# A change to a kernel

A Trainium2 kernel in raw Bass. Each change is traced through the code before it is run; then its result is given, and at the end why.

## The inputs

From the reference program:

~~~python
kernel_name = 'mk_flamingo_gated_d2_seqx_r8_cc2f31'
~~~

The reference program's inputs, by name, type and shape:

~~~text
x: float32 [4, 256, 256]
ctx_512: float32 [4, 256, 64]
g_xattn: float32 [2]
g_ffn: float32 [2]
L0_xattn_Wq: float32 [64, 64]
L0_xattn_Wk: float32 [64, 64]
L0_xattn_gamma_raw: float32 []
L0_ffn_gate_weight: float32 [8, 256]
L0_ffn_gate_up_weights: float32 [8, 352, 256]
L0_ffn_down_weights: float32 [8, 256, 176]
L0_ffn_shared_gate_up: float32 [704, 256]
L0_ffn_shared_down: float32 [256, 352]
L1_xattn_Wq: float32 [2048, 256]
L1_xattn_w_kc_q: float32 [16, 128, 192]
L1_xattn_w_kc_kv: float32 [16, 128, 64]
L1_xattn_W_qr: float32 [16, 192, 64]
L1_xattn_W_kr: float32 [16, 64, 64]
L1_xattn_Wo: float32 [256, 2048]
L1_ffn_gate_w: float32 [256, 16]
L1_ffn_expert_bias: float32 [16]
L1_ffn_shared_gate_w: float32 [256, 128]
L1_ffn_shared_up_w: float32 [256, 128]
L1_ffn_shared_down_w: float32 [128, 256]
L1_ffn_experts_gate_up: float32 [16, 256, 256]
L1_ffn_experts_down: float32 [16, 128, 256]
~~~

## The kernel

This version passes the check below. Parts that the changes do not touch are left out, as marked.

~~~python
from contextlib import ExitStack
import numpy as np
import concourse.bass as bass
from concourse import mybir
F32 = mybir.dt.float32
F32R = mybir.dt.float32r
U32 = mybir.dt.uint32
I32 = mybir.dt.int32
BF16 = mybir.dt.bfloat16
ALU = mybir.AluOpType
ACT = mybir.ActivationFunctionType
AX_X = mybir.AxisListType.X
P = 128
B, S, D = 4, 256, 256
T = B * S
NT = T // P
KD = D // P
NCH = T // 512
C = 64
TOPK = int(S * 0.3)
# ... lines 21 to 29 left out
CELL = 2 * 2 * P + D
# ... lines 31 to 36 left out
H, KH, CQ, R = 16, 128, 192, 64
NPAIR = H // 2
JT = 2 * CQ // P
WC = 2 * 2 * P + D
PW = 2 * D + 2 * CQ + 2 * C + 2 * D
PR = 2 * 2 * CQ + 2 * C
GOFF = KD * 2 * CQ
FOFF = GOFF + 2 * JT * C
FW = FOFF + D
NEG = -3.0e38
def build(nc, a, out):
    with ExitStack() as ctx:
# ... lines 49 to 54 left out
        bank = [ctx.enter_context(nc.psum_tensor(f"bank{i}", [P, 512], F32)) for i in range(8)]
        x = sb("x", [P, NT, D])
        xn = sb("xn", [P, NT, D])
# ... lines 58 to 72 left out
        kv = sb("kv", [P, NT, 2 * C])
# ... lines 74 to 92 left out
        blank = sb("blank", [P, D])
# ... lines 94 to 104 left out
        with ExitStack() as st:
            def lsb(name, shape, dt=F32):
                return st.enter_context(nc.sbuf_tensor(name, shape, dt))
            wqk = lsb("wqk", [C, 2, C])
            trigk = lsb("trigk", [P, 2, 2, C])
            kvc = lsb("kvc", [P, NT, C])
            kvs = lsb("kvs", [P, NT, C])
            ctxT = lsb("ctxT", [C, T])
            bmat = lsb("bmat", [C, C])
            pT = lsb("pT", [C, T])
            sim = lsb("sim", [P, NT, S])
            sig = lsb("sig", [P, NT, S])
            adj = lsb("adj", [P, NT, S])
            left = lsb("left", [P, NT, S])
            tri_raw = lsb("route_tri_raw", [P, 2 * P])
            best = lsb("best", [P, NT, 8])
            pw = [lsb(f"pair_w{i}", [P, PW]) for i in range(2)]
            pr = [lsb(f"pair_r{i}", [R, PR]) for i in range(2)]
        with ExitStack() as st:
            def lsb(name, shape, dt=F32):
                return st.enter_context(nc.sbuf_tensor(name, shape, dt))
            cosq = lsb("cosq", [P, JT, S])
            sinq = lsb("sinq", [P, JT, S])
# ... lines 128 to 134 stand in the diff
            den = lsb("den", [P, 2, 2])
# ... lines 136 to 143 stand in the diff
            cells = lsb("moe_w", [P, E1 * CELL])
            cst = lsb("route_const", [P, NCST])
            ohs = lsb("one_hots", [P, NT, 2, E1])
            chosen = lsb("chosen", [P, NT, E1], BF16)
            wts = lsb("pick_weight", [P, NT, 2])
            wsum = lsb("pick_weight_sum", [P, NT])
            cmp_n = lsb("route_cmp", [P, E1, 8])
            nblk = lsb("route_nblk", [P, E1])
            umul = lsb("route_umul", [P, E1, E1])
            base = lsb("route_base", [P, E1])
            off = lsb("route_off", [P, E1])
            capv = lsb("route_capv", [P, NT, E1])
            slotv = lsb("route_slotv", [P, NT, E1])
            smul = lsb("route_smul", [P, NT, 2, E1])
            slot_u = lsb("route_slot_at", [P, 2 * NT], U32)
            slot_of = lsb("route_slot", [P, 2 * NT])
            reach = lsb("route_reach", [P, 2 * NT, NBLK + 1])
            in_blk = lsb("route_in_blk", [P, 2 * NT, NBLK])
            blk_val = lsb("route_blk_val", [P, 2 * NT, 2, NBLK], BF16)
# ... lines 163 to 176 left out
            xg = [lsb(f"moe_x{i}", [P, D]) for i in range(NGB)]
# ... lines 178 to 181 left out
            ysb = [lsb(f"moe_y{i}", [P, D]) for i in range(NYB)]
            yback = [xn, lsb("moe_back", [P, NT, D])]
        xn2 = nc.dram_tensor("xn_slots", (E1 * T, D), F32, kind="Internal").ap()
        y2 = nc.dram_tensor("y_rows", (2 * T, D), F32, kind="Internal").ap()
        folds = nc.dram_tensor("folds", (NPAIR, P, FW), F32, kind="Internal").ap()
        class Seq:
            def __init__(self, eng, name):
                self.eng, self.sem, self.n = eng, sem(name), 0
            def did(self, ins):
                self.n += 1
                ins.then_inc(self.sem, 1)
            def wait(self):
                self.eng.wait_ge(self.sem, self.n)
            def link(self, ins):
                self.did(ins)
# ... lines 197 to 204 left out
        s_kv, s_kvT, s_ksh, s_ksl = sems("kv", "roped", "transposed", "h_ready", "l_ready")
# ... lines 206 to 215 left out
        s_q, s_cs, s_rp, s_qh, s_ql = sems(
            "q", "done", "cos_sin_ready", "rope_done", "stack_h_ready",
            "stack_l_ready")
        s_sc, s_nm, s_ex, s_rd, s_tr, s_ev = sems(
            "softmax", "scores_done", "max_ready", "exp_ready", "inverse_sum_ready",
            "probs_transposed", "probsT_ready")
        s_pn = [sem(f"softmax_probs{h}_ready") for h in range(2)]
        s_av, s_c, s_y, s_xa = sems(
            "values", "done", "ready", "projected", "added")
# ... lines 225 to 235 left out
        class Norm:
# ... lines 237 to 253 left out
            def scale(self, dve, seq):
# ... lines 255 to 261 left out
                for t in range(4 * self.hf, 4 * self.hf + 4):
                    ins = nc.vector.tensor_scalar(xn[:, t, :], x[:, t, :], mv[:, t, 0:1], rstd[:, t:t + 1],
                                                  ALU.subtract, ALU.mult)
                    if t % 2:
                        ins.then_inc(self.ln, 1)
            def views(self, g):
                t0 = 4 * self.hf + 2 * g
                cols = slice(t0 * P, (t0 + 2) * P)
                return bank[self.banks[g]][:].rearrange("p (k n) -> p k n", k=KD), xT_h[:, :, cols], xT_l[:, :, cols]
# ... lines 271 to 280 left out
            def act_high(self, act):
                for g in range(2):
                    b, h, _ = self.views(g)
                    act.wait_ge(self.tr, 2 * self.i + g + 1)
                    nc.scalar.activation(h, b, ACT.Copy).then_inc(self.h, 1)
            def low(self, dve):
                for g in range(2):
                    b, h, lo = self.views(g)
                    dve.wait_ge(self.h, 2 * self.i + g + 1)
                    nc.vector.tensor_tensor(lo, b, h, ALU.subtract).then_inc(self.l, 1)
# ... lines 291 to 301 left out
        class Router:
# ... lines 303 to 308 left out
            def pe_logits(self, pe):
                self.norm.pe_whole(pe)
                pe.wait_ge(s_rgl, 1)
                ne, cols = self.ne, slice(self.hf * 512, (self.hf + 1) * 512)
                parts = [(xh, rh, k) for xh, rh in ((xT_h, rg_h), (xT_h, rg_l), (xT_l, rg_h)) for k in range(KD)]
                for m, (xh, rh, k) in enumerate(parts):
                    last = nc.tensor.matmul(bank[self.tbank][0:ne, :], rh[:, self.layer, k, 0:ne], xh[:, k, cols],
                                            start=(m == 0), stop=(m == len(parts) - 1))
                last.then_inc(self.lT, 1)
            def act_logits(self, act):
                act.wait_ge(self.lT, self.hf + 1)
                nc.scalar.activation(lgT[0:self.ne, :], bank[self.tbank][0:self.ne, :],
                                     ACT.Copy).then_inc(self.lTc, 1)
# ... lines 322 to 346 left out
        def route0_shift(r, dve, seq):
# ... lines 348 to 350 left out
            nc.vector.tensor_tensor(sel[:, ts, 0:E0], r.lg, wide(rmax[:, ts], E0), ALU.subtract).then_inc(r.shift, 1)
# ... lines 352 to 373 left out
        def comb_act(r, act):
            act.wait_ge(r.cT, r.hf + 1)
            nc.scalar.activation(combT[:, r.hf * 512:(r.hf + 1) * 512], bank[r.cbank][0:E0, :],
                                 ACT.Copy).then_inc(r.cTc, 1)
        def rows_act(r, act):
            act.wait_ge(r.row, r.hf + 1)
            nc.scalar.activation(rows[:, r.hf * 512:(r.hf + 1) * 512], bank[6][:], ACT.Copy).then_inc(r.rowc, 1)
# ... lines 381 to 405 left out
        def rank_pe(pe, hf):
            pe.wait_ge(s_chosen, hf + 1)
            ps, t0 = ranks[hf], 4 * hf
            nc.tensor.matmul(ps[:, 0:4, :], tri[:, 0:P], chosen[:, t0:t0 + 4, :], start=True, stop=False,
                             skip_group_check=True)
            for t in range(t0):
                nc.tensor.matmul(ps[:, 0:5, :], tri[:, P:2 * P], chosen[:, t:t + 1, :].broadcast_to([P, 5, E1]),
                                 start=False, stop=False, skip_group_check=True)
            for t in range(3 + hf):
                last = nc.tensor.matmul(ps[:, t + 1:4 + hf, :], tri[:, P:2 * P],
                                        chosen[:, t0 + t:t0 + t + 1, :].broadcast_to([P, 3 + hf - t, E1]),
                                        start=False, stop=(t == 2 + hf), skip_group_check=True)
# ... lines 418 to 449 left out
        def owners(seq):
# ... lines 451 to 460 left out
            seq.link(nc.vector.tensor_tensor(first_of[:], g, first_of[:], ALU.subtract))
# ... lines 462 to 468 left out
        def place(dve, seq):
            seq.link(nc.vector.scalar_tensor_tensor(out=off[:], in0=base[:], scalar=float(P),
                                                    in1=cst[:, C_CAP:C_CAP + E1], op0=ALU.mult, op1=ALU.subtract))
# ... lines 472 to 480 left out
            seq.link(nc.vector.tensor_tensor(in_blk[:], reach[:, :, 0:NBLK], reach[:, :, 1:NBLK + 1],
                                             ALU.subtract))
# ... lines 483 to 510 left out
        class Ffn:
# ... lines 512 to 521 left out
            def run(self, eng, body, hooks):
                for c in range(2 * self.n - 1):
                    first, count = self.loops[c // self.n]
                    at = c % self.n - first
                    if at <= 0 or at >= count:
                        if c in hooks:
                            hooks[c]()
                    if at == 0 and count:
# ... lines 530 to 532 left out
                    elif at < 0 or at >= count:
# ... lines 534 to 542 left out
            def low_gateup(self, pool, st):
                b = st.b
                pool.wait_ge(self.wgh, st.k + 1)
                nc.gpsimd.tensor_tensor(wt_l[b][:, 0:GU], raw[b][:, 0:GU], wt_h[b][:, 0:GU],
                                        ALU.subtract).then_inc(self.wgl, 1)
            def low_down(self, pool, st):
                b = st.b
                pool.wait_ge(self.wdh, st.k + 1)
                nc.gpsimd.tensor_tensor(wt_l[b][:, GU:WC], raw[b][:, GU:WC], wt_h[b][:, GU:WC],
                                        ALU.subtract).then_inc(self.wdl, 1)
            def split_gateup(self, act, st):
                act.wait_ge(self.raw_g[st.b], st.loads * 16)
                nc.scalar.activation(wt_h[st.b][:, 0:GU], raw[st.b][:, 0:GU], ACT.Copy).then_inc(self.wgh, 1)
            def split_down(self, act, st):
                act.wait_ge(self.raw_d[st.b], st.loads * 16)
                nc.scalar.activation(wt_h[st.b][:, GU:WC], raw[st.b][:, GU:WC], ACT.Copy).then_inc(self.wdh, 1)
# ... lines 559 to 561 left out
            def act_high(self, act, st):
                act.wait_ge(self.hid, st.k + 1)
                nc.scalar.activation(hid_h[st.b][:], hid[st.b][:], ACT.Copy).then_inc(self.hh, 1)
# ... lines 565 to 580 left out
            def low(self, eng, vec, st):
                eng.wait_ge(self.hh, st.k + 1)
                vec.tensor_tensor(hid_l[st.b][:], hid[st.b][:], hid_h[st.b][:],
                                        ALU.subtract).then_inc(self.hl, 1)
            def add(self, dve, st):
                dve.wait_ge(self.down, st.k + 1)
                for t in range(4):
                    last = nc.vector.scalar_tensor_tensor(
                        out=x[:, 4 * st.hf + t, :], in0=bank[4 + t // 2][:, (t % 2) * D:(t % 2 + 1) * D],
# ... lines 590 to 598 left out
            def gateup(self, pe, st):
                for wp, xps in ((wt_h, (xT_h, xT_l)), (wt_l, (xT_h,))):
                    pe.wait_ge(self.wgh if wp is wt_h else self.wgl, st.k + 1)
                    for g in range(2):
                        for xp in xps:
                            for kt in range(KD):
                                last = nc.tensor.matmul(
                                    bank[2 * st.b + g][:], wp[st.b][:, (2 * kt + g) * P:(2 * kt + g + 1) * P],
                                    xp[:, kt, st.hf * 512:(st.hf + 1) * 512],
                                    start=(wp is wt_h and xp is xT_h and kt == 0),
                                    stop=(wp is wt_l and kt == KD - 1))
                last.then_inc(self.gu, 1)
            def clear_sum(self, pe, hf):
                if hf:
                    pe.wait_ge(self.acc, hf)
                for j in range(2):
                    nc.tensor.matmul(bank[4 + j][:], zero[:, 0:P], zero[:], start=True, stop=False,
                                     skip_group_check=True)
            def pe_down(self, pe, st):
# ... lines 618 to 620 left out
                for hp, wps in ((hid_h, (wt_h, wt_l)), (hid_l, (wt_h,))):
                    pe.wait_ge(self.hh if hp is hid_h else self.hl, st.k + 1)
                    for t in range(4):
                        for wp in wps:
                            last = nc.tensor.matmul(bank[4 + t // 2][:, (t % 2) * D:(t % 2 + 1) * D],
                                                    hp[st.b][:, t * P:(t + 1) * P], wp[st.b][:, GU:WC],
                                                    start=(self.layer == 1 and t % 2 == 0 and hp is hid_h
                                                           and wp is wt_h),
                                                    stop=(hp is hid_l), skip_group_check=True)
# ... lines 630 to 701 left out
        class Step:
            def __init__(self, n, c, ii=None):
                self.n, self.c, self.ii = n, c, ii
                self.loop = ii is not None
# ... lines 706 to 712 left out
        class Blocks:
# ... lines 714 to 732 left out
            def values(self, eng, at, b, top):
                n = min(4, NBLK - b)
                _, got = nc.values_load_multi_w_load_instructions(
                    at[0:1, b:b + n], engines=[eng], min_val=0, max_val=top,
                    skip_runtime_bounds_check_because="the value is held under its limit by the minimum before it")
                return {b + i: v for i, v in enumerate(got)}
            def prog_sp(self, sp):
                sp.wait_ge(s_owner, 1)
                row = {}
                for b in range(NBLK):
                    if b % 4 == 0:
                        row.update(self.values(mybir.EngineType.SP, row_at, b, E1 * T - P))
# ... lines 745 to 772 left out
            def down(self, pe, b, cell):
# ... lines 774 to 776 left out
                nc.tensor.matmul(bank[6 + b % 2][:, 0:D], hmT[b % 2][:], cells[:, bass.ds(cell + GU, D)],
                                 start=True, stop=True).then_inc(s_mdn, 1)
            def prog_pe(self, pe):
                pe.wait_ge(s_cell, 16)
                pe.wait_ge(s_owner, 1)
                cell = self.values(mybir.EngineType.PE, cell_at, 0, (E1 - 1) * CELL)
                self.turn(pe, 0)
                self.turn(pe, 1)
                for b in range(NBLK + 2):
# ... lines 786 to 791 left out
                    if b % 4 == 3 and b + 1 < NBLK:
                        cell.update(self.values(mybir.EngineType.PE, cell_at, b + 1, (E1 - 1) * CELL))
                    if b + 2 < NBLK:
                        self.turn(pe, b + 2)
            def act_turned(self, act, b):
# ... lines 797 to 799 left out
                nc.scalar.activation(xgT[b % 2][:], bank[b % 2][:, 0:KD * P].rearrange("p (k n) -> p k n", k=KD),
                                     ACT.Copy).then_inc(s_mx, 1)
# ... lines 802 to 806 left out
            def act_y(self, act, b):
# ... lines 808 to 810 left out
                nc.scalar.activation(ysb[b % NYB][:], bank[6 + b % 2][:, 0:D], ACT.Copy).then_inc(s_my, 1)
# ... lines 812 to 863 left out
        blocks = Blocks()
        ffn0 = Ffn(0, N0, ((0, 0), (0, 0)))
        ffn1 = Ffn(1, 1, ())
        ffn0_first, ffn1_first, ffn1_second = Step(N0, 0), Step(1, 0), Step(1, 1)
        s_top, s_rep = sems("topk", "eight_found", "eight_taken")
        kth, rounds = (TOPK - 1) % 8, (TOPK + 7) // 8
        HN = NT // 2
        def wq_of(b, h, k):
            return pw[b][:, h * D + k * P:h * D + (k + 1) * P]
        def wkq_of(b, h):
            return pw[b][:, 2 * D + h * CQ:2 * D + (h + 1) * CQ]
        def wkv_of(b, h):
            o = 2 * D + 2 * CQ + h * C
            return pw[b][:, o:o + C]
        def wo_of(b, h):
            o = 2 * D + 2 * CQ + 2 * C + h * D
            return pw[b][:, o:o + D]
        def m_of(w, k, j):
            return w[:, k * 2 * CQ + j * P:k * 2 * CQ + (j + 1) * P]
# ... lines 883 to 897 stand in the diff
                self.softmax, self.rest, self.q, self.more = softmax, rest, q, more
            def unit(self, n, lag):
# ... lines 900 to 908 stand in the diff
                return (FIRST_COS_AT if self.first else COS_AT).get(n) if self.q else None
# ... lines 910 to 924 stand in the diff
                return self.q and n == F_AT and not self.first
        def run_laps(slot, eng, first, last):
            for n in range(NU):
                if n in first:
                    first[n]()
                slot(n, Lap(0, 0, 1, first=True, softmax=False, rest=False))
            for n in range(NU):
                slot(n, Lap(1, 1, 1, rest=False))
            with eng.Fori(0, (NPAIR - 4) // 2) as ii:
                for h in range(2):
                    for n in range(NU):
                        slot(n, Lap(ii * 2 + (2 + h), h, ii + 2))
            for i in (NPAIR - 2, NPAIR - 1):
                for n in range(NU):
                    slot(n, Lap(i, i % 2, i // 2 + 1, more=i < NPAIR - 1))
            for n in range(NU):
                slot(n, Lap(NPAIR, 0, None, q=False, more=False))
            for n in range(LAST_SLOTS):
                if n in last:
                    last[n]()
                slot(n, Lap(NPAIR + 1, 1, None, q=False, more=False, softmax=False))
        with nc.Block() as block:
            @block.sync
            def _(sp):
# ... lines 949 to 953 left out
                def load_pair(i):
                    pair = (i + 2) % NPAIR
# ... lines 956 to 966 left out
                for i in range(NPAIR - 2):
# ... lines 968 to 976 left out
                def load_attention():
                    sp.wait_ge(s_upd, B)
                    for b in range(2):
                        sp.wait_ge(s_stored[b], 16 * (NPAIR // 2 - 1))
# ... lines 981 to 987 left out
                def clear_slots(i):
                    sp.dma_start(xn2.rearrange("(c p n) d -> c p n d", c=CLEARS, p=P)[i],
                                 blank[:].unsqueeze(1).broadcast_to([P, E1 * T // P // CLEARS, D])).then_inc(s_clr, 16)
                sp.wait_ge(s_zz, 2)
                for i in range(NPAIR - 2, CLEARS):
                    clear_slots(i)
                with sp.Fori(0, (NPAIR - 2) // 2) as ii:
                    for b in range(2):
# ... lines 996 to 998 left out
                        sp.wait_ge(s_rp, ii * (4 * JT) + 2 * JT * (b + 1))
                        load_rope_folds(ii * 2 + (b + 2), b)
                        clear_slots(ii * 2 + b)
                sp.wait_ge(s_rp, NPAIR * 2 * JT)
# ... lines 1003 to 1007 left out
            def _(pool):
# ... lines 1009 to 1019 left out
                nc.gpsimd.tensor_tensor(rg_l[:], rg_raw[:], rg_h[:], ALU.subtract).then_inc(s_rgl, 1)
# ... lines 1021 to 1023 left out
                def low_part(i, b, m):
                    cols = slice(m * WSTEP, (m + 1) * WSTEP)
                    pool.wait_ge(s_wh, i * WPARTS + (m + 1))
                    nc.gpsimd.tensor_tensor(w_l[b][:, cols], w_raw[b][:, cols], w_h[b][:, cols],
                                            ALU.subtract).then_inc(s_wl, 1)
                def slot(n, lap):
                    m = lap.weights(n)
                    if m is not None:
                        low_part(lap.i + 1, 1 - lap.b, m)
# ... lines 1033 to 1041 left out
            def _(pe):
                def fold(i):
# ... lines 1044 to 1054 left out
                    for g in range(2 * JT):
# ... lines 1056 to 1058 left out
                    for h in range(2):
                        last = nc.tensor.matmul(bank[7][h * C:(h + 1) * C, D:2 * D], wkv_of(b, h),
                                                wo_of(b, h), start=True, stop=True, skip_group_check=True)
                    last.then_inc(s_f, 1)
                def add_transposed(b, bk):
                    pe.wait_ge(s_adj, b + 1)
                    for m in range(4):
                        c, r = m // 2, m % 2
                        nc.tensor.matmul(bank[bk][:, c * S + r * P:c * S + (r + 1) * P],
                                         adj[:, 2 * b + r, c * P:(c + 1) * P], ident[:],
                                         start=(m == 0), stop=False, is_transpose=True,
                                         skip_group_check=True)
                    nc.tensor.matmul(bank[bk][:], ident[:], adj[:, 2 * b:2 * b + 2, :],
                                     start=False, stop=True, skip_group_check=True).then_inc(s_adjT, 1)
# ... lines 1073 to 1087 left out
                def similarity(g):
                    for t in (2 * g, 2 * g + 1):
# ... lines 1090 to 1092 left out
                        last = nc.tensor.matmul(bank[5 + g % 2][:, (t % 2) * S:(t % 2 + 1) * S],
                                                pT[:, t * P:(t + 1) * P], ctxT[:, g * S:(g + 1) * S],
# ... lines 1095 to 1099 left out
                for t in range(NT):
                    last = nc.tensor.matmul(bank[t // 4][:, (t % 4) * P:(t % 4 + 1) * P], kv[:, t, :],
# ... lines 1102 to 1122 left out
                pe.wait_ge(s_fcp, 4 * (NPAIR - 1) + KD)
                def first_comb():
                    pe.wait_ge(s_fcp, 4 * NPAIR)
# ... lines 1126 to 1129 left out
                def q_step(i, b, n, bk=None):
                    c, j = n // JT, J_OF[n % JT]
                    bk = n % 2 if bk is None else bk
# ... lines 1133 to 1144 left out
                def rope_step(i, b, loads, c):
                    if c == 0:
                        pe.wait_ge(s_g[b], loads * 16)
                    if not ((isinstance(i, int) and i == 0) and c == 0):
                        pe.wait_ge(s_ql, i * 2 + c)
                    whole = [c * JT + m for m in range(JT) if J_OF[m] != 1]
                    mixed = [c * JT + m for m in range(JT) if J_OF[m] == 1][0]
                    for w in range(2):
                        pe.wait_ge(s_cs, i * 12 + (2 * whole[1] + w + 1))
                        for h, n in enumerate(whole):
                            nc.tensor.matmul(bank[2][h * C:(h + 1) * C, :], g_of(w_raw[b], 4 * h + w),
                                             qr[n][:, w, :], start=(w == 0), stop=False, skip_group_check=True)
                    pe.wait_ge(s_cs, i * 12 + (2 * mixed + 2))
                    for h in range(2):
                        last = nc.tensor.matmul(bank[2][h * C:(h + 1) * C, :], g_of(w_raw[b], 2 + h),
                                                qr[mixed][:, h, :], start=False, stop=True, skip_group_check=True)
                    last.then_inc(s_rp, JT)
                def scores(j, jb, u):
                    if u % 4 == 0:
                        pe.wait_ge(s_ql, j * 2 + (u // 4 + 1))
                    if u >= 2 or not (isinstance(j, int) and j == 0):
                        pe.wait_ge(s_ex, j * 8 + (u - 1))
                    keys = slice((u // 2) * S, (u // 2 + 1) * S)
                    for h in range(2):
                        o = bank[4 + u % 2][:, h * S:(h + 1) * S]
                        q = qs[jb][h][:, u * P:(u + 1) * P]
                        nc.tensor.matmul(o, q, ks_h[:, keys], start=True, stop=False)
                        last = nc.tensor.matmul(o, q, ks_l[:, keys], start=False, stop=True)
                    last.then_inc(s_sc, 1)
                def transpose_probs(j, u):
                    pe.wait_ge(s_pn[0], j * 8 + (u + 1))
                    pe.wait_ge(s_pn[1], j * 8 + (u + 1))
                    pe.wait_ge(s_ev, j * 8 + (u + 1))
                    for h in range(2):
                        for k in range(2):
                            last = nc.tensor.matmul(bank[6][:, (2 * h + k) * P:(2 * h + k + 1) * P],
# ... lines 1181 to 1206 stand in the diff
                    if unit:
# ... lines 1208 to 1223 stand in the diff
                    n_att[0].pe_whole(pe)
                    q_step(0, 0, 0, 6)
                pe.wait_ge(s_zr, 1)
                ffn0.prog_pe(pe, {1: lambda: rows_pe(route[0][0], pe),
                                  N0 - 4: transposed_second_half,
                                  N0 + 3: lambda: rows_pe(route[0][1], pe),
                                  2 * N0 - 5: lambda: n_att[0].pe_transpose(pe)},
                             {0: first_comb, N0 - 2: lambda: n_ffn0[1].pe_transpose(pe),
                              N0 - 1: lambda: route[0][1].pe_turn_logits(pe),
                              N0 + 2: lambda: comb_pe(route[0][1], pe), 2 * N0 - 2: first_q_step},
                             lambda: route[0][1].pe_logits(pe))
                q_step(0, 0, 1, 7)
                run_laps(slot, pe, {Q3_AT - 1: lambda: n_att[1].pe_transpose(pe), Q3_AT: lambda: n_att[1].pe_whole(pe)},
                         {3: lambda: n_ffn1[0].pe_transpose(pe)})
                route[1][0].pe_logits(pe)
                route[1][0].pe_turn_logits(pe)
                ffn1.gateup(pe, ffn1_first)
                n_ffn1[1].pe_transpose(pe)
                rank_pe(pe, 0)
# ... lines 1243 to 1254 left out
            def _(act):
                for c in range(NCH):
                    act.wait_ge(s_ct, c + 1)
                    nc.scalar.activation(ctxT[:, c * 512:(c + 1) * 512], bank[c][0:C, :],
                                         ACT.Copy).then_inc(s_ctc, 1)
                act.wait_ge(s_bm, 1)
                nc.scalar.activation(bmat[:], bank[2][0:C, 0:C], ACT.Copy).then_inc(s_bmc, 1)
                for c in range(NCH):
                    act.wait_ge(s_pt, c + 1)
                    nc.scalar.activation(pT[:, c * 512:(c + 1) * 512], bank[3 + c][0:C, :],
                                         ACT.Copy).then_inc(s_ptc, 1)
                def similarity_out(g):
                    act.wait_ge(s_sim, g + 1)
                    for dst, s_done in ((left, s_left), (sim, s_simc)):
                        nc.scalar.activation(dst[:, 2 * g:2 * g + 2, :],
                                             bank[5 + g % 2][:].rearrange("p (t n) -> p t n", t=2),
                                             ACT.Copy).then_inc(s_done, 1)
# ... lines 1272 to 1274 left out
                for c in range(NCH):
                    last = nc.scalar.activation(ks_h[:, c * 512:(c + 1) * 512], bank[c][:], ACT.Copy)
                last.then_inc(s_ksh, 1)
                def fold_out(i):
# ... lines 1279 to 1281 left out
                    for k in range(KD):
                        act.wait_ge(s_f, 3 * i + k + 1)
                        nc.scalar.activation(f[:, k * 2 * CQ:(k + 1) * 2 * CQ], bank[2 + k][:, 0:2 * CQ],
                                             ACT.Copy).then_inc(s_fcp, 1)
                    act.wait_ge(s_f, 3 * i + 3)
                    nc.scalar.activation(f[:, GOFF:FOFF], bank[4][:, 0:FOFF - GOFF], ACT.Copy).then_inc(s_fcp, 1)
                    last = nc.scalar.activation(f[:, FOFF:FW], bank[7][:, D:2 * D], ACT.Copy)
# ... lines 1289 to 1300 left out
                nc.scalar.activation(tri[:], tri_raw[:], ACT.Copy)
                nc.scalar.activation(rg_h[:], rg_raw[:], ACT.Copy).then_inc(s_rgh, 1)
# ... lines 1303 to 1305 left out
                nc.scalar.activation(zero[:], hid[0][:], ACT.Copy).then_inc(s_zr, 1)
# ... lines 1307 to 1317 left out
                fold_out(NPAIR - 2)
                fold_out(NPAIR - 1)
                def q_high(i, b, c):
                    act.wait_ge(s_rp, i * 6 + (3 * c + 3))
                    for h in range(2):
                        last = nc.scalar.activation(qs[b][h][0:C, c * 512:(c + 1) * 512],
                                                    bank[2][h * C:(h + 1) * C, :], ACT.Copy)
                    last.then_inc(s_qh, 1)
                def exps(j, u):
                    act.wait_ge(s_nm, j * 8 + (u + 1))
                    for h in range(2):
                        last = nc.scalar.activation(ex[u % 2][:, h, :], bank[4 + u % 2][:, h * S:(h + 1) * S],
                                                    ACT.Exp, bias=negm[:, u % 2, h:h + 1],
                                                    accum_out=den[:, u % 2, h:h + 1])
                    last.then_inc(s_ex, 1)
                def normalise(j, u):
                    act.wait_ge(s_rd, j * 8 + (u + 1))
                    nc.scalar.activation(pn[u % 2][:, 1, :], ex[u % 2][:, 1, :], ACT.Copy,
                                         scale=rden[:, u % 2, 1:2]).then_inc(s_pn[1], 1)
# ... lines 1337 to 1348 stand in the diff
                        act.wait_ge(s_fcp, 4 * NPAIR)
                    elif m == 0:
                        act.wait_ge(s_w[b], (loads - 1) * 32)
                    nc.scalar.activation(w_h[b][:, cols], w_raw[b][:, cols], ACT.Copy).then_inc(s_wh, 1)
                def high_f(i, b):
                    nc.scalar.activation(fo[b][:], w_raw[b][:, FOFF:FW], ACT.Copy).then_inc(s_fc, 1)
                def slot(n, lap):
                    unit = lap.unit(n, 1)
                    if unit:
                        normalise(unit[0], unit[2])
                    unit = lap.unit(n, TURNED)
                    if unit:
                        probs_out(unit[0], unit[2])
                    half = lap.q_out(n)
                    if half:
                        q_high(*half)
                    unit = lap.unit(n, 0)
                    if unit:
                        exps(unit[0], unit[2])
                    if lap.projection(n):
                        high_f(lap.i, lap.b)
# ... lines 1370 to 1378 stand in the diff
                    if i == 0:
                        high_f(0, 0)
                def second_rows():
                    comb_act(route[0][1], act)
                    rows_act(route[0][1], act)
                def norm_second_half():
                    n_ffn0[1].act_high(act)
                    route[0][1].act_logits(act)
                ffn0.prog_act(act, {1: lambda: rows_act(route[0][0], act),
                                    N0 - 3: lambda: n_ffn0[1].act_root(act),                                     N0 - 1: norm_second_half,
                                    N0: lambda: route0_act(route[0][1], act),
                                    N0 + 3: lambda: n_att[0].act_root(act), N0 + 4: lambda: first_high_parts(0),
                                    2 * N0 - 5: lambda: n_att[0].act_high(act),
                                    2 * N0 - 4: lambda: first_high_parts(1)},
                              {0: lambda: comb_act(route[0][0], act), N0 + 2: second_rows})
                def split_first_tile():
                    act.wait_ge(ffn0.down, 2 * N0)
                    ffn1.first_splits(act)
                    ffn1.split_down(act, ffn1_second)
                act.sem_inc(s_ev, 1)
                act.sem_inc(s_c, 1)
# ... lines 1400 to 1413 left out
            def _(dve):
# ... lines 1415 to 1426 left out
                for h in range(2):
                    last = nc.vector.tensor_tensor(kv[:, :, h * C:(h + 1) * C], kvc[:], kvs[:], ALU.add)
# ... lines 1429 to 1464 left out
                seq.did(nc.vector.tensor_tensor(cc[:, 1:2], tg[:, 0:1], cc[:, 0:1], ALU.subtract))
# ... lines 1466 to 1475 left out
                for c in range(NCH):
                    last = nc.vector.tensor_tensor(ks_l[:, c * 512:(c + 1) * 512], bank[c][:],
                                                   ks_h[:, c * 512:(c + 1) * 512], ALU.subtract)
# ... lines 1479 to 1517 left out
                    dve.wait_ge(route[0][1].rowc, 2)
                def first_cos_sin():
                    dve.wait_ge(s_trig, 32)
                    cos_sin(0, 0, 6)
                def cos_sin(i, n, bk=None, part=None):
                    if not (isinstance(i, int) and i == 0):
                        dve.wait_ge(s_rp, i * (2 * JT) + JT * (n // JT) - JT)
                    dve.wait_ge(s_q, i * 6 + (n + 1))
                    q2 = bank[n % 2 if bk is None else bk][:].rearrange("p (b s) -> p b s", b=2)
                    j = J_OF[n % JT]
                    to = [qr[n][:, w, :].rearrange("p (b s) -> p b s", b=2) for w in range(2)]
                    if j == 1:
                        for h in range(2) if part is None else (part,):
                            hs = slice(h * C, (h + 1) * C)
                            for w, tab in ((0, cosq), (1, sinq)):
                                last = nc.vector.tensor_tensor(
                                    to[h][w * C:(w + 1) * C, :, :], q2[hs, :, :],
                                    tab[hs, j:j + 1, :].broadcast_to([C, 2, S]), ALU.mult)
                            last.then_inc(s_cs, 1)
                    else:
# ... lines 1538 to 1550 stand in the diff
                        "p (h n) -> p h n", h=2), AX_X, ALU.max, negate=True).then_inc(s_nm, 1)
                def inverse(j, u):
                    dve.wait_ge(s_ex, j * 8 + (u + 1))
                    nc.vector.reciprocal(rden[:, u % 2, :], den[:, u % 2, :]).then_inc(s_rd, 1)
                def normalise(j, u):
                    dve.wait_ge(s_rd, j * 8 + (u + 1))
                    nc.vector.tensor_scalar(pn[u % 2][:, 0, :], ex[u % 2][:, 0, :], rden[:, u % 2, 0:1], None,
                                            ALU.mult).then_inc(s_pn[0], 1)
                def add(j, b):
                    dve.wait_ge(s_y, j * 4 + (b + 1))
                    nc.vector.scalar_tensor_tensor(
                        out=x[:, 2 * b:2 * b + 2, :], in0=bank[3][:].rearrange("p (t d) -> p t d", t=2),
                        scalar=tg[:, 1:2], in1=x[:, 2 * b:2 * b + 2, :],
                        op0=ALU.mult, op1=ALU.add).then_inc(s_xa, 1)
                def slot(n, lap):
                    unit, before = lap.unit(n, 0), lap.unit(n, 1)
                    if before:
                        inverse(before[0], before[2])
                    if unit:
# ... lines 1570 to 1576 stand in the diff
                        add(batch[0], batch[2])
                    if m is not None:
                        cos_sin(lap.i, m[0], part=m[1])
                find_eight(0)
                take_eight(0)
                ffn0.prog_dve(dve, {2: lambda: dve.wait_ge(route[0][0].rowc, 1),
                                    N0 - 5: threshold_second_half, N0 - 4: update_second_half,
                                    N0 - 3: lambda: n_ffn0[1].scale(dve, seq), N0 - 1: low_second_half,
                                    N0: lambda: route0_shift(route[0][1], dve, seq), N0 + 1: lambda: route0_choose(route[0][1], dve, seq),
                                    N0 + 2: second_rows, N0 + 3: lambda: n_att[0].scale(dve, seq),
                                    2 * N0 - 5: lambda: n_att[0].low(dve)}, topk_round, first_cos_sin)
                dve.sem_inc(s_xa, 1)
                dve.wait_ge(ffn0.acc, 2)
                n_att[1].stats(seq)
                cos_sin(0, 1, 7)
                n_att[1].scale(dve, seq)
                def norm_for_ffn():
                    dve.wait_ge(s_xa, (NPAIR - 1) * B + 3)
                    n_ffn1[0].stats(seq)
                run_laps(slot, dve, {Q3_AT - 1: lambda: n_att[1].low(dve)},
                         {1: norm_for_ffn, 2: lambda: n_ffn1[0].scale(dve, seq), 3: lambda: n_ffn1[0].low(dve)})
                dve.wait_ge(s_xa, NPAIR * B + 1)
                dve.wait_ge(s_rp, NPAIR * 2 * JT)
# ... lines 1600 to 1624 left out
def constants():
    sq, cq = rope_tables(S, CQ)
    half = CQ // 2
    turned = (np.arange(CQ) + half) % CQ
    sign = np.where(np.arange(CQ) < half, 1.0, -1.0).astype(np.float32)
    sq_m = (sq[:, turned] * sign[None, :]).T
    pack = lambda t: np.concatenate([t, t]).reshape(JT, P, S).transpose(1, 0, 2)
    sk, ck = rope_tables(S, C)
# ... lines 1633 to 1653 left out
def layouts(v):
# ... lines 1655 to 1660 left out
    r0 = np.zeros((D, E1), np.float32)
# ... lines 1662 to 1664 left out
    def ffn_tile(gate, up, down):
        return np.concatenate([gate[0:P], up[0:P], gate[P:D], up[P:D], down], axis=1)
    gu = v["L0_ffn_gate_up_weights"]
    gate = gu[:, 0:F0].reshape(P, R0, D)
    up = gu[:, F0:2 * F0].reshape(P, R0, D)
    down = v["L0_ffn_down_weights"].transpose(0, 2, 1).reshape(P, R0, D)
    rows = NSH * P
    sgu = np.zeros((2, rows, D), np.float32)
    sgu[:, 0:FS0] = v["L0_ffn_shared_gate_up"].reshape(2, FS0, D)
    sd = np.zeros((rows, D), np.float32)
# ... lines 1675 to 1683 left out
    wq = v["L1_xattn_Wq"].reshape(H, KH, D)
    wo = v["L1_xattn_Wo"].T.reshape(H, KH, D)
    turned = (np.arange(CQ) + CQ // 2) % CQ
    pw, pr = [], []
    for i in range(NPAIR):
# ... lines 1689 to 1694 left out
        cut = [[m[:, 0:P] for m in both[0]], [m[:, P:CQ] for m in both[0]],
               [m[:, 0:C] for m in both[1]], [m[:, C:CQ] for m in both[1]]]
# ... lines 1697 to 1700 left out
def kernel(**inputs):
# ... lines 1702 to 1707 left out
    out = nc.dram_tensor("out", (P, NT, D), F32, kind="ExternalOutput").ap()
    build(nc, aps, out)
    r = run_bass_kernel_spmd(nc, [{f"in_{k}": v for k, v in arrays.items()}], core_ids=[0])
    return r.results[0]["out"].transpose(1, 0, 2).reshape(B, S, D)
~~~

## The check

Each version is built for the chip and then run in the instruction-level simulator with its race detector on. The run must end, and the outputs must be finite and agree with the reference within bounds. A version can fail by a data race, a semaphore race, a deadlock, NaN or inf, wrong values, a read of memory that it has not written, or a refusal by the build. The simulator fills memory that was never written with NaN and refuses most reads of bytes that still belong to an earlier tile. The race detector takes semaphore waits and drains, with what follows from them, as order. Queue order serves between TensorE's matmuls and transposes, except in the row-tile case below; on another engine it does not order a compute instruction's write after an earlier compute instruction's read, whatever the distance. It also counts as data races, when nothing orders them, two engines on one PSUM bank and 32-partition quadrant, reads included; two matmuls from different row tiles of one tiling mode into one bank and quadrant; and two Pool instructions in which different Q7 cores both read or both write the same 16 partitions, the cores being counted from each operand's start partition. A wait on an engine's compute instruction covers its earlier compute instructions. Most reads of SBUF or PSUM bytes last written under another tensor's name are refused, padding included.

## Change 1, to the kernel above

~~~diff
--- before.py
+++ after.py
@@ -128,7 +128,7 @@
             w_h = [lsb(f"att_w_h{i}", [P, GOFF], F32R) for i in range(2)]
             w_l = [lsb(f"att_w_l{i}", [P, GOFF], F32R) for i in range(2)]
             qr = [lsb(f"qr{i}", [P, 2, 512]) for i in range(2 * JT)]
-            gap = lsb("att_gap", [P, 8192 - JT * 1024])
+            gap = lsb("att_gap", [P, 6144 - JT * 1024])
             fo = [lsb(f"att_f{i}", [P, D]) for i in range(2)]
             qs = [[lsb(f"qs{i}_{h}", [P, T], F32R) for h in range(2)] for i in range(2)]
             negm = lsb("negm", [P, 2, 2])
@@ -136,8 +136,8 @@
             rden = lsb("rden", [P, 2, 2])
             ex = [silu[i][:].rearrange("p (h s) -> p h s", h=2) for i in range(2)]
             pn = [hid[i][:].rearrange("p (h s) -> p h s", h=2) for i in range(2)]
-            pT2 = [lsb(f"probsT{i}", [P, 2, 2, S]) for i in range(2)]
-            cv = [lsb(f"c{i}", [P, S]) for i in range(2)]
+            pT2 = [lsb(f"probsT{i}", [P, 2, 2, S]) for i in range(4)]
+            cv = [lsb(f"c{i}", [P, 2 * S]) for i in range(2)]
         with ExitStack() as st:
             def lsb(name, shape, dt=F32):
                 return st.enter_context(nc.sbuf_tensor(name, shape, dt))
@@ -883,15 +883,16 @@
         def g_of(w, j):
             return w[:, GOFF + j * C:GOFF + (j + 1) * C]
         J_OF = (0, 2, 1)
-        Q_AT, FIRST_Q_AT = {1: 1, 2: 2, 3: 3, 5: 4, 6: 5}, {1: 2, 4: 3, 5: 4, 6: 5}
+        Q_AT, FIRST_Q_AT = {0: 1, 1: 2, 3: 3, 4: 4, 5: 5}, {1: 2, 3: 3, 4: 4, 5: 5}
         COS_AT, FIRST_COS_AT = {0: (0, None), 1: (1, None), 2: (2, 0), 3: (2, 1), 4: (3, None), 5: (4, None), 6: (5, 0), 7: (5, 1)}, {1: (2, None), 4: (3, None), 5: (4, None), 6: (5, 0), 7: (5, 1)}
-        NEXT_Q_AT, R_AT, FIRST_R_AT = 7, 4, 2
-        Q_OUT_AT, LAST_Q_OUT_AT, F_AT, W_AT = 5, 1, 4, {1: 0, 4: 1}
+        NEXT_Q_AT, R_AT, FIRST_R_AT, LAST_R_AT = 7, 6, 6, 2
+        Q_OUT_AT, LAST_Q_OUT_AT, F_AT, W_AT = 7, 3, 6, {1: 0, 4: 1}
         WPARTS, WSTEP = 2, GOFF // 2
         NU, LAST_SLOTS = NT, 5
         Q3_AT = {m: n for n, m in FIRST_Q_AT.items()}[JT]
-        Q_LOW_AT, LAST_Q_LOW_AT = {5: 0, 7: 1}, {1: 0, 3: 1}
-        TURNED, VALUES, PROJECTED, ADDED = 2, 4, 5, 6
+        Q_LOW_AT, LAST_Q_LOW_AT = (7,), (3,)
+        TURNED, VALUES = 2, 6
+        PROJECTED, ADDED = {True: (7, 6), False: (6, 5)}, {True: (8, 7), False: (7, 6)}
         class Lap:
             def __init__(self, i, b, loads, first=False, softmax=True, rest=True, q=True, more=True):
                 self.i, self.b, self.loads, self.first = i, b, loads, first
@@ -900,9 +901,14 @@
                 if n >= lag:
                     return (self.i - 1, 1 - self.b, n - lag) if self.softmax else None
                 return (self.i - 2, self.b, n - lag + NU) if self.rest else None
-            def batch(self, n, lag):
-                at = self.unit(n, lag)
-                return None if at is None or at[2] % 2 else (at[0], at[1], at[2] // 2)
+            def half(self, n):
+                at = self.unit(n, VALUES)
+                return None if at is None or at[2] % 4 else (at[0], at[2] // 4)
+            def batch(self, n, lags):
+                for b, lag in enumerate(lags):
+                    at = self.unit(n, lag)
+                    if at is not None and at[2] % 4 == 2 * b:
+                        return at[0], at[1], at[2] // 2
             def q_tile(self, n):
                 return (FIRST_Q_AT if self.first else Q_AT).get(n) if self.q else None
             def cos_tile(self, n):
@@ -910,15 +916,15 @@
             def rope(self, n):
                 if self.q and n == (FIRST_R_AT if self.first else R_AT):
                     return self.i, self.b, self.loads, 0
-                return (self.i - 1, 1 - self.b, None, 1) if self.softmax and n == 0 else None
+                return (self.i - 1, 1 - self.b, None, 1) if self.softmax and n == LAST_R_AT else None
             def q_out(self, n):
                 if self.q and n == Q_OUT_AT:
                     return self.i, self.b, 0
                 return (self.i - 1, 1 - self.b, 1) if self.softmax and n == LAST_Q_OUT_AT else None
             def q_low(self, n):
                 if self.q and n in Q_LOW_AT:
-                    return self.i, self.b, 0, Q_LOW_AT[n]
-                return (self.i - 1, 1 - self.b, 1, LAST_Q_LOW_AT[n]) if self.softmax and n in LAST_Q_LOW_AT else None
+                    return self.i, self.b, 0
+                return (self.i - 1, 1 - self.b, 1) if self.softmax and n in LAST_Q_LOW_AT else None
             def weights(self, n):
                 return W_AT.get(n) if self.more and not self.first else None
             def projection(self, n):
@@ -1181,26 +1187,28 @@
                                                     pn[u % 2][:, h, k * P:(k + 1) * P], ident[:],
                                                     start=True, stop=True, is_transpose=True)
                     last.then_inc(s_tr, 1)
-                def values(j, b):
-                    pe.wait_ge(s_ev, j * 8 + (2 * b + 3))
-                    pe.wait_ge(s_c, j * 4 + (b + 1))
-                    for k in range(2):
-                        for h in range(2):
-                            last = nc.tensor.matmul(bank[7][h * C:(h + 1) * C, 0:S],
-                                                    kv[:, 2 * b + k, 0:C], pT2[b % 2][:, h, k, :],
-                                                    start=(k == 0), stop=(k == 1), skip_group_check=True)
+                def values(j, g):
+                    pe.wait_ge(s_ev, j * 8 + (4 * g + 5))
+                    pe.wait_ge(s_c, j * 2 + (g + 1))
+                    for b in (2 * g, 2 * g + 1):
+                        for k in range(2):
+                            for h in range(2):
+                                last = nc.tensor.matmul(bank[7][h * C:(h + 1) * C, (b % 2) * S:(b % 2 + 1) * S],
+                                                        kv[:, 2 * b + k, 0:C], pT2[b][:, h, k, :],
+                                                        start=(k == 0), stop=(k == 1), skip_group_check=True)
                     last.then_inc(s_av, 1)
                 def project(j, jb, b):
                     if b == 0:
                         pe.wait_ge(s_fc, j + 1)
                     pe.wait_ge(s_xa, j * 4 + (b + 1))
-                    pe.wait_ge(s_c, j * 4 + (b + 2))
+                    pe.wait_ge(s_c, j * 2 + (b // 2 + 2))
                     for t in range(2):
-                        last = nc.tensor.matmul(bank[3][:, t * D:(t + 1) * D], cv[b % 2][:, t * P:(t + 1) * P],
+                        last = nc.tensor.matmul(bank[3][:, t * D:(t + 1) * D],
+                                                cv[b // 2][:, (2 * (b % 2) + t) * P:(2 * (b % 2) + t + 1) * P],
                                                 fo[jb][:], start=True, stop=True)
                     last.then_inc(s_y, 1)
                 def slot(n, lap):
-                    unit, rope, batch = lap.unit(n, 0), lap.rope(n), lap.batch(n, VALUES)
+                    unit, rope, half = lap.unit(n, 0), lap.rope(n), lap.half(n)
                     if unit:
                         scores(*unit)
                     unit = lap.unit(n, TURNED)
@@ -1208,16 +1216,14 @@
                         transpose_probs(unit[0], unit[2])
                     if rope:
                         rope_step(*rope)
-                        if batch:
-                            values(batch[0], batch[2])
+                    if half:
+                        values(*half)
                     m = lap.q_tile(n)
                     if m is not None:
                         q_step(lap.i, lap.b, m)
                     if n == NEXT_Q_AT and lap.more:
                         q_step(lap.i + 1, 1 - lap.b, 0)
-                    if batch and not rope:
-                        values(batch[0], batch[2])
-                    batch = lap.batch(n, PROJECTED)
+                    batch = lap.batch(n, PROJECTED[lap.q])
                     if batch:
                         project(*batch)
                 def first_q_step():
@@ -1337,12 +1343,12 @@
                 def probs_out(j, u):
                     act.wait_ge(s_tr, j * 8 + (u + 1))
                     r = u % 2
-                    nc.scalar.activation(pT2[(u // 2) % 2][:, :, :, r * P:(r + 1) * P],
+                    nc.scalar.activation(pT2[u // 2][:, :, :, r * P:(r + 1) * P],
                                          bank[6][:].rearrange("p (h k n) -> p h k n", h=2, k=2),
                                          ACT.Copy).then_inc(s_ev, 1)
-                def values_high(j, b):
-                    act.wait_ge(s_av, j * 4 + (b + 1))
-                    nc.scalar.activation(cv[b % 2][:], bank[7][:, 0:S], ACT.Copy).then_inc(s_c, 1)
+                def values_high(j, g):
+                    act.wait_ge(s_av, j * 2 + (g + 1))
+                    nc.scalar.activation(cv[g][:], bank[7][:], ACT.Copy).then_inc(s_c, 1)
                 def high_part(i, b, loads, m):
                     cols = slice(m * WSTEP, (m + 1) * WSTEP)
                     if m == 0 and isinstance(i, int) and i < 2:
@@ -1370,9 +1376,9 @@
                     m = lap.weights(n)
                     if m is not None:
                         high_part(lap.i + 1, 1 - lap.b, lap.loads + lap.b, m)
-                    batch = lap.batch(n, VALUES)
-                    if batch:
-                        values_high(batch[0], batch[2])
+                    half = lap.half(n)
+                    if half:
+                        values_high(*half)
                 def first_high_parts(i):
                     for m in range(WPARTS):
                         high_part(i, i, 1, m)
@@ -1538,13 +1544,13 @@
                         for w, tab in ((0, cosq), (1, sinq)):
                             nc.vector.tensor_tensor(to[w], q2, tab[:, j:j + 1, :].broadcast_to([P, 2, S]),
                                                     ALU.mult).then_inc(s_cs, 1)
-                def q_low(i, b, c, h):
+                def q_low(i, b, c):
                     dve.wait_ge(s_qh, i * 2 + (c + 1))
                     cols = slice(c * 512, (c + 1) * 512)
-                    ins = nc.vector.tensor_tensor(qs[b][h][C:P, cols], bank[2][h * C:(h + 1) * C, :],
-                                                  qs[b][h][0:C, cols], ALU.subtract)
-                    if h:
-                        ins.then_inc(s_ql, 1)
+                    for h in range(2):
+                        ins = nc.vector.tensor_tensor(qs[b][h][C:P, cols], bank[2][h * C:(h + 1) * C, :],
+                                                      qs[b][h][0:C, cols], ALU.subtract)
+                    ins.then_inc(s_ql, 1)
                 def maxima(j, u):
                     dve.wait_ge(s_sc, j * 8 + (u + 1))
                     nc.vector.tensor_reduce(negm[:, u % 2, :], bank[4 + u % 2][:].rearrange(
@@ -1570,7 +1576,7 @@
                         maxima(unit[0], unit[2])
                     if before:
                         normalise(before[0], before[2])
-                    half, m, batch = lap.q_low(n), lap.cos_tile(n), lap.batch(n, ADDED)
+                    half, m, batch = lap.q_low(n), lap.cos_tile(n), lap.batch(n, ADDED[lap.q])
                     if half:
                         q_low(*half)
                     if batch:
~~~

### Trace

1. The diff, hunk by hunk.
- `gap` shrinks from `8192 - JT * 1024` to `6144 - JT * 1024` columns, so `fo`, `qs`, `negm`, `den` and `rden` move down.
- `pT2` goes from 2 to 4 buffers; each `cv` goes from `S` to `2 * S` columns.
- Slot tables change: `Q_AT`, `FIRST_Q_AT`, `R_AT`, `LAST_R_AT`, `Q_OUT_AT`, `F_AT`, `Q_LOW_AT`, `VALUES = 6`. `PROJECTED` and `ADDED` become pairs of lags keyed by `lap.q`.
- `Lap` gains `half`; `batch` takes two lags; `rope` uses `LAST_R_AT`; `q_low` loses its head index.
- PE: `values` covers two batches in bank 7, with `s_ev`, `s_c`, `s_av`; `project` reads `cv[b // 2]` into bank 3; `slot` is reordered.
- ACT: `probs_out` writes `pT2[u // 2]`; `values_high` copies all of bank 7.
- DVE: `q_low` does both heads; `add` uses `ADDED[lap.q]`.

2. Placement. JT = 3 and GOFF = 768. The second scope runs `cosq` and `sinq` to byte 6144, `w_h` and `w_l` to 18432, six `qr` to 43008, `gap` to 55296 (formerly 63488), `fo` to 57344, `qs` to 73728. In the first scope `pw[1]` is 54272 to 60416 and `pr` ends at 67584. Does the new `fo` or `qs` overwrite pair weights still in use? Their printed last readers are the fold matmuls. `fold_out(NPAIR - 1)` waits `s_f` at `3 * i + 3` on ACT, ahead of `high_f(0, 0)` and every `q_high`. That closes for the printed readers. Net growth is 2 KiB, small. What the third scope loads over these bytes near the end lies in omitted lines.

3. Counts for `values`. ACT gives `act.sem_inc(s_ev, 1)` and `act.sem_inc(s_c, 1)` first. After `probs_out(j, u)`, `s_ev` is 8j + u + 2. `values(j, 0)` waits 8j + 5, which is unit 3; `values(j, 1)` waits 8j + 9, which is unit 7. `s_c` after `values_high(j, g)` is 2j + g + 2; `values` waits 2j + g + 1, the previous copy, and `project` waits `j * 2 + (b // 2 + 2)`, the copy of its own half. These agree.
`half` fires at n = 6 (unit 0 of i - 1) and n = 2 (unit 2 - 6 + 8 = 4 of i - 2), so each pair has two halves.

4. Bank 7 accumulation. Does the second batch's `start=(k == 0)` spoil the first? The Trainium skill's PSUM page says a `first_mm` clears written-bits over the bank for the quadrants written, not the data. Batch 0's two matmuls per head are already finished, and the heads lie on partitions 0-63 and 64-127, different quadrants. Closed.

5. Reuse of `pT2` and `cv`. `probs_out(j, 0)` at lap j + 1, n = 2 rewrites `pT2[0]`, read by `values(j - 1, 0)` at lap j, n = 6. ACT has waited `s_av` for that in `values_high`. `pT2[2]` is rewritten at n = 6, after `values_high(j - 1, 1)` at n = 2. `cv[0]` is rewritten after `values(j, 0)` at n = 6, which follows `project(j - 1, ·, 1)` at n = 0 on PE; the `s_av` wait covers it. Closed.

6. Rope order in a middle lap. `rope_step(i, ·, 0)` runs at n = 6, `q_out` and `q_low` at n = 7; `rope_step(i - 1, ·, 1)` runs at n = 2, its `q_out` and `q_low` at n = 3. `scores` of unit 4 at n = 4 waits `s_ql` at 2j + 2, supplied by DVE at n = 3. Q tile 2 at n = 1 uses bank 0 after cosine tile 0 at n = 0; tiles 3, 4, 5 at n = 3, 4, 5 follow cosine tiles 1, 2, 3 at n = 1, 3, 4. No circular demand appears. The waits inside `q_step` are omitted.
For `fo`: `high_f(i)` at n = 6 follows `exps(6)`, whose chain `s_nm` from `s_sc` covers `project(i - 2, ·, 3)` at n = 4. Closed.

7. Projections in a lap with q true, lags (7, 6). n = 7: `unit(7, 7)` = unit 0 of i - 1, batch 0. n = 0: lag 6 gives unit 2 of i - 2, batch 1. n = 3: lag 7 gives unit 4, batch 2. n = 4: lag 6 gives unit 6, batch 3.
Adds, lags (8, 7): n = 0 unit 0, n = 1 unit 2, n = 4 unit 4, n = 5 unit 6, all of i - 2. Each pair gets four of each while q stays true, and each add follows its projection.

8. Is every batch still hit when q turns false? NPAIR = 8. Lap 7 is `Lap(i, i % 2, i // 2 + 1, more=i < NPAIR - 1)`, q true. Lap 8 is `Lap(NPAIR, 0, None, q=False, more=False)`.
Projections of pair 6:
- Lap 7, lags (7, 6): n = 7 gives batch 0. Batch 1 needs unit 2 at lag 6, so n = 8, beyond NU = 8 slots.
- Lap 8, lags (6, 5): n = 0 gives units 2 and 3. The lag-6 test needs `at[2] % 4 == 0`, and 2 fails; the lag-5 test needs 2, and 3 fails. n = 1 gives units 3 and 4, and both fail. n = 2 gives unit 4 at lag 6, batch 2. n = 3 gives unit 6 at lag 5, batch 3.
`project(6, ·, 1)` is never emitted.

9. The adds of pair 6. In lap 7, lag 8 reaches only i - 2 = 5, so `add(6, 0)` would fall at n = 0 of lap 8. There the lags are (7, 6): unit 1 at lag 7 fails, unit 2 at lag 6 gives batch 1. Batch 2 comes at n = 3 and batch 3 at n = 4. `add(6, 0)` is never emitted.

10. Counts at the transition. `s_y` is 24 after pairs 0 to 5 and 25 after `project(6, ·, 0)`. `s_xa` is 1 from `dve.sem_inc(s_xa, 1)` plus 24 adds, 25.
DVE at lap 8, n = 0 meets `add(6, 1)`: `dve.wait_ge(s_y, j * 4 + (b + 1))`, that is 26. The next PE increment of `s_y` is `project(6, ·, 2)` at n = 2, which waits `pe.wait_ge(s_xa, j * 4 + (b + 1))`, that is 27. `s_xa` is 25 and only DVE's adds raise it.

11. Could another path release it? `s_y` is printed as incremented only by `project`, and `s_xa` only by `add` and the single initial increment; DVE stands ahead of any further add. Even with DVE past this point, two adds would be needed to reach 27, and the second, `add(6, 2)`, needs `project(6, ·, 2)` itself. PE may also stop sooner, at lap 8's later scores or transposes, which need DVE maxima. The cycle is closed on every schedule. Later, `dve.wait_ge(s_xa, (NPAIR - 1) * B + 3)` could not be met either.

12. Weighing. The value counts, buffer reuse, bank 7 groups and rope order hold in the printed lines. The switch of lags with `lap.q` skips one projection and one add of pair 6, and DVE and PE then wait on each other. This is certain, whereas any overlay trouble from the smaller `gap` is only possible and unseen. The forecast is a hang near the end of attention, at lap 8.

Verdict before the run: it deadlocks (chance of passing: 3 in 100).

### Result

The version deadlocked.

~~~text
DeadlockException: Deadlock detected!
simulate(): machine quiescent with 29 timeline(s) still parked — deadlock:
  core 0 I-294: parked on SemWait { wait: SyncWait { sync_type: semaphore, id: 148, ant_name: Some("q_rope_done"), wait_mode: sem_ge_imm, wait_value: Some(48), wait_reg: None }, receive_overhead_ns: 0 }
  core 0 I-3267: parked on SemWait { wait: SyncWait { sync_type: semaphore, id: 157, ant_name: Some("softmax_probs0_ready"), wait_mode: sem_ge_imm, wait_value: Some(57), wait_reg: None }, receive_overhead_ns: 12 }
  core 0 I-5403: parked on SemWait { wait: SyncWait { sync_type: semaphore, id: 154, ant_name: Some("softmax_inverse_sum_ready"), wait_mode: sem_ge_imm, wait_value: Some(57), wait_reg: None }, receive_overhead_ns: 8 }
  core 0 I-7058: parked on SemWait { wait: SyncWait { sync_type: semaphore, id: 161, ant_name: Some("values_projected"), wait_mode: sem_ge_imm, wait_value: Some(26), wait_reg: None }, receive_overhead_ns: 7 }
[cut]
~~~

## Trying a fix

Steps 8 to 10 found this fault: `values_projected` parked at 26 is DVE in `add(6, 1)`, and the two softmax waits at 57 are its followers in pair 7. A repair can choose lags per pair: pair 6 late in lap 8, pair 7 early, since `norm_for_ffn` needs 31.

~~~diff
--- before.py
+++ after.py
@@ -910,4 +910,6 @@
                     if at is not None and at[2] % 4 == 2 * b:
                         return at[0], at[1], at[2] // 2
+            def late(self, n):
+                return self.q or (self.softmax and n < VALUES)
             def q_tile(self, n):
                 return (FIRST_Q_AT if self.first else Q_AT).get(n) if self.q else None
@@ -1224,5 +1226,5 @@
                     if n == NEXT_Q_AT and lap.more:
                         q_step(lap.i + 1, 1 - lap.b, 0)
-                    batch = lap.batch(n, PROJECTED[lap.q])
+                    batch = lap.batch(n, PROJECTED[lap.late(n)])
                     if batch:
                         project(*batch)
@@ -1577,5 +1579,5 @@
                     if before:
                         normalise(before[0], before[2])
-                    half, m, batch = lap.q_low(n), lap.cos_tile(n), lap.batch(n, ADDED[lap.q])
+                    half, m, batch = lap.q_low(n), lap.cos_tile(n), lap.batch(n, ADDED[lap.late(n)])
                     if half:
                         q_low(*half)
~~~

In lap 8 pair 6 now projects at slots 0, 3, 4 and adds at 0, 1, 4, 5; pair 7 projects at 6 and 7 and first adds at 7. Lap 9 adds at 0, 3, 4, so `s_xa` is 31 before `norm_for_ffn` and ends at 33. No new space is taken. The remaining risk is a race or overlay behind omitted loads and hooks, which the hang may have hidden; passing is more likely than not. Chance of passing: 70 in 100.

The patched version passed the check.

The run confirms that laps 8 and 9 emit every projection and add the counted waits need, and no race or overlay fault that the hang hid showed in the simulator; the patched version was not run on a chip. This cures the fault: no wait is added, and the halves and both sets of lags stay. Against change 1, batches 2 and 3 of pair 6 project one slot later in lap 8, and its batches 1 to 3 add one slot later. `lap.late(n)` stands at both places that used `lap.q`, which no run tested apart.

## Why change 1 failed

The deciding rule is the code's: each skipped increment is missing from a counted wait, so an item of a pair must be emitted exactly once, although the pair spans two laps. Before the change one lag of 5 for `PROJECTED` and one of 6 for `ADDED` served all laps, so a pair kept its lags across the switch of `q`. A chip would hang too, since the emitted program lacks the increment; not run.

The trace in hindsight. Steps 8 to 10 decided the result and hold. Step 11's "PE may also stop sooner" is borne out: the park at 57 fits `transpose_probs(7, 0)`, which stands before the `s_xa` wait for 27 that step 10 named. Its last claim also recounts: 1 + 24 + 3 + 2 = 30 before the wait for 31.

The patched version settles, for the simulator, the open overlay doubt of step 2 and the omitted `q_step` waits of step 6, since it keeps those lines. Both had rested on left-out lines.

To carry over. When a software pipeline's lag depends on a flag of the current lap, enumerate the slots on both sides of the flag's switch for a work item that spans it, and check that each item is emitted exactly once against the counted semaphores.
